# A change to a kernel

A Trainium2 kernel in raw Bass. Each change is traced through the code before it is run; then its result is given, and at the end why.

## The inputs

From the reference program:

~~~python
kernel_name = 'mk_adaln_d1_jaxref_r8_09df8c'
~~~

The reference program's inputs, by name, type and shape:

~~~text
L0_attn_x: float32 [32, 256, 128]
L0_attn_wq: float32 [128, 128]
L0_attn_wk: float32 [128, 128]
L0_attn_wv: float32 [128, 128]
L0_attn_wgq: float32 [128, 64]
L0_attn_wgk: float32 [128, 64]
L0_attn_wgv: float32 [128, 64]
L0_attn_r_out_w: float32 [64, 128]
L0_attn_gate_local_w: float32 [16, 8]
L0_attn_gate_remote_w: float32 [16, 8]
L0_attn_w_out: float32 [128, 128]
L0_ffn_gate_w1: float32 [128, 128]
L0_ffn_gate_b1: float32 [128]
L0_ffn_gate_w2: float32 [8, 128]
L0_ffn_gate_b2: float32 [8]
L0_ffn_W1: float32 [512, 128]
L0_ffn_b1: float32 [512]
L0_ffn_W2: float32 [128, 512]
L0_ffn_b2: float32 [128]
L0_ffn_TW1: float32 [8, 512, 128]
L0_ffn_Tb1: float32 [8, 512]
L0_ffn_TW2: float32 [8, 128, 512]
L0_ffn_Tb2: float32 [8, 128]
L0_c: float32 [32, 128]
L0_wmod: float32 [128, 768]
~~~

## The kernel

This version passes the check below. Parts that the changes do not touch are left out, as marked.

~~~python
from contextlib import ExitStack
import numpy as np
import concourse.bass as bass
from concourse import mybir
F32 = mybir.dt.float32
BF16 = mybir.dt.bfloat16
ALU = mybir.AluOpType
ACT = mybir.ActivationFunctionType
AX = mybir.AxisListType
P = 128
D = 128
H, HD = 16, 8
LH = 8
W = 32
NL = 64
E = 8
HALF = 2 * W
BIG = 1e30
def adaln_block(nc, ins, out):
    x_d = ins["L0_attn_x"]
    B, S, _ = x_d.shape
    F = ins["L0_ffn_W1"].shape[0]
    T = S // P
    NB = S // W
    BT = P // W
    POOL = S // NL
    G = H // 4
    LG = LH // 4
    J = P // E
    GB = 8
    NG = B // GB
# ... lines 32 to 38 stand in the diff
        def sem(name):
            return ctx.enter_context(nc.semaphore(name))
        SB = [ctx.enter_context(nc.psum_tensor(f"SB{k}", [P, 512], F32)) for k in range(4)]
        WB = [ctx.enter_context(nc.psum_tensor(f"WB{k}", [P, 512], F32)) for k in range(4)]
        wq, wk = sb("wq", [P, D]), sb("wk", [P, D])
        wv = sb("wv", [P, D])
        wgq, wgk = sb("wgq", [P, NL]), sb("wgk", [P, NL])
        wgv = sb("wgv", [P, NL])
        r_out = sb("r_out", [P, T, D])
        w_out_half = sb("w_out_half", [P, D])
# ... lines 49 to 53 left out
        PT = sb("PT", [P, G * 2 * S + 2 * P])
        PT_sum = sb("PT_sum", [P, G, S])
        wmod = PT[:, 0:6 * D]
        W1 = PT[:, 6 * D:6 * D + F].rearrange("p (c h) -> p c h", c=F // P)
        W2 = PT[:, 6 * D + F:6 * D + 2 * F]
        gate_w1, gate_w2, ga_row = (PT[0:n, 6 * D + 2 * F + k * P:6 * D + 2 * F + (k + 1) * P]
                                    for k, n in enumerate((P, E, B)))
        gate_col = sb("gate_col", [P, 2])
        gate_w1T, gate_w2T = sb("gate_w1T", [P, D]), sb("gate_w2T", [P, E])
        gate_b1, gate_b2 = sb("gate_b1", [P, 1]), sb("gate_b2", [E, 1])
        b1_col, b2_col = sb("b1_col", [P, FC]), sb("b2_col", [P, 1])
        tb1, tb2 = sb("tb1", [E, F]), sb("tb2", [E, D])
        W1T, W2T = sb("W1T", [P, F]), sb("W2T", [P, FC, D])
        TW1 = sb("TW1", [P, F // J, D])
        TW2 = sb("TW2", [P, D // J, F])
# ... lines 69 to 78 stand in the diff
        wait_carrier = sb("wait_carrier", [1, 1])
        minus_half, eps_row = sb("minus_half", [P, T]), sb("eps_row", [P, T])
        siluT = sb("siluT", [P, B])
        saT, ca1T, sbT, cb1T, gbT = (sb(n, [P, B]) for n in ("saT", "ca1T", "sbT", "cb1T", "gbT"))
        GA = sb("GA", [P, B * D])
# ... lines 84 to 86 left out
        st_a, st_d = sb("st_a", [P, T, 6]), sb("st_d", [P, T, 6])
        mv_a, mv_d = sb("mv_a", [P, T, 2]), sb("mv_d", [P, T, 2])
        ve_a, ve_d = sb("ve_a", [P, T]), sb("ve_d", [P, T])
        rstd_a, rstd_d = sb("rstd_a", [P, T]), sb("rstd_d", [P, T])
        xn_a, xn_d = sb("xn_a", [P, T, D]), sb("xn_d", [P, T, D])
        hT, hpT = sb("hT", [P, S]), sb("hpT", [P, NL])
# ... lines 93 to 98 left out
        GQT, GKT = sb("GQT", [P, S]), sb("GKT", [NL, NL])
        GKBD = sb("GKBD", [P, LH, NL])
        V_rows = sb("V_rows", [P, T, D])
        VBD = sb("VBD", [P, NB, 4, HD * G])
        GVBD = sb("GVBD", [P, 2, LG, W])
# ... lines 104 to 112 stand in the diff
        gT = sb("gT", [E, B])
        e_rows = sb("e_rows", [E, E, J])
        Gd = sb("Gd", [P, NG * J * GB])
# ... lines 116 to 122 stand in the diff
         wqT_ready, attn_w_ready, gate_w_done, gate_w_ready, masks_ready, wT_done, wT_ready) = (sem(n) for n in (
             "mod_loaded", "attn_loaded", "w_loaded", "tw_loaded", "x_loaded", "mask_ready", "zeros_ready",
             "head_ready", "silu_exp", "silu_ready", "siluT_done", "siluT_ready", "mod_done", "mod_ready",
             "ga_ready", "ga_stored", "ga_loaded", "wqT_done", "wqT_ready", "attn_w_ready", "gate_w_done",
             "gate_w_ready", "masks_ready", "wT_done", "wT_ready"))
        (stat_a, aggr_a, eps_a, rstd_a_s, xn_a_s, xT_done, hT_ready, hp_ready, qk_done, qt_ready, km_ready,
         k_ready, pts_ready, gqk_done, gq_ready, gkbd_ready) = (sem(n) for n in (
             "stat_a", "aggr_a", "eps_a", "rstd_a_s", "xn_a_s", "xT_done", "hT_ready", "hp_ready", "qk_done",
             "qt_ready", "km_ready", "k_ready", "pts_ready", "gqk_done", "gq_ready", "gkbd_ready"))
        (s_ready, mx_ready, s_sub, p_ready, gv_done, gvbd_ready, v_done, vrows_ready, v_stored, vbd_loaded,
         ls_ready, lmx_ready,
         ls_sub, pl_ready, gates_done, tg_ready) = (sem(n) for n in (
# ... lines 135 to 144 stand in the diff
                             "hid_done", "hid_summed"))
# ... lines 146 to 151 stand in the diff
                ap = ap.unsqueeze(a)
            return ap.to_broadcast(shape)
        def at_least(eng, s, value):
            if not isinstance(value, int) or value > 0:
                eng.wait_ge(s, value)
        def bank_free(eng, it, *users):
            for lag, s, per, n in users:
                b = it - lag
                if isinstance(it, int) and not 0 <= b < B:
                    continue
                at_least(eng, s, per * b + n)
                return
        def pipeline(eng, step, after=None):
            for it in range(4):
                step(it)
# ... lines 167 to 174 left out
        def has(it, lag):
            return not isinstance(it, int) or 0 <= it - lag < B
# ... lines 177 to 201 left out
        def _(sp):
            def load_x(b):
                sp.dma_start(x_all[:, bass.ds(b * S, S)].rearrange("p (t d) -> p t d", t=T),
                             x_d[bass.ds(b, 1)].rearrange("b (t p) d -> p (b t) d", p=P)).then_inc(x_loaded, 16)
            def load(weights, loaded):
                for dst, src in weights:
                    sp.dma_start(dst[:] if not isinstance(dst, bass.AP) else dst, src).then_inc(loaded, 16)
# ... lines 209 to 211 left out
            def step(it):
                if has(it, 0):
                    sp.wait_ge(x_loaded, 16 * (it + 1))
                    if not isinstance(it, int) or it + 1 < B:
                        load_x(it + 1)
# ... lines 217 to 227 stand in the diff
            step(1)
            step(2)
            with sp.Fori(3, B - 1) as it:
# ... lines 231 to 236 stand in the diff
                    sp.dma_start(out[bass.ds(g * GB + j, 1)].rearrange("b (t p) d -> p (b t) d", p=P),
                                 o_sb[j % 2][:].rearrange("p (t d) -> p t d", t=T)).then_inc(stored[j % 2], 16)
            for k in range(2):
                sp.wait_ge(stored[k], 16 * B // 2)
        @block.gpsimd
        def _(pool):
# ... lines 243 to 248 left out
            nc.gpsimd.memset(r_out[:], 0.0).then_inc(zeros_ready, 1)
# ... lines 250 to 253 left out
            nc.gpsimd.memset(VBD[:], 0.0).then_inc(pv_done, 1)
# ... lines 255 to 259 left out
            def inv_std(b, aggr, mv, ve, eps, rstd, rstd_s):
                pool.wait_ge(aggr, T * (b + 1))
                nc.gpsimd.tensor_tensor(ve[:], mv[:, :, 1], eps_row[:], ALU.add).then_inc(eps, 1)
                pool.wait_ge(eps, b + 1)
                nc.gpsimd.tensor_tensor(rstd[:], ve[:], minus_half[:], ALU.pow).then_inc(rstd_s, 1)
            def step(it):
                if has(it, 1):
                    b = it - 1
                    pool.wait_ge(k_ready, b + 1)
                    nc.gpsimd.tensor_tensor(KM[:, :, W:KW], bc(K_ch[:], [P, 4, S], 1), bc(bd_scale[:], [P, 4, S], 2), ALU.mult
                                            ).then_inc(km_ready, 1)
                if has(it, 0):
                    inv_std(it, aggr_a, mv_a, ve_a, eps_a, rstd_a, rstd_a_s)
                if has(it, 4):
                    inv_std(it - 4, aggr_d, mv_d, ve_d, eps_d, rstd_d, rstd_d_s)
                if has(it, 2):
                    b = it - 2
                    both = PT[:, 0:G * 2 * S].rearrange("p (g k s) -> p g k s", g=G, k=2)
                    for i in range(2):
                        pool.wait_ge(pt_copied, 4 * b + 2 * (i + 1))
                        pair = slice(2 * i, 2 * i + 2)
                        nc.gpsimd.tensor_tensor(PT_sum[:, pair, :], both[:, pair, 0, :], both[:, pair, 1, :], ALU.add
                                                ).then_inc(pts_ready, 1)
                if has(it, 1):
                    b = it - 1
                    pool.wait_ge(gq_ready, 2 * (b + 1))
                    nc.gpsimd.tensor_tensor(GKBD[0:NL], bc(GKT[:], [NL, LH, NL], 1),
                                            bc(head[0:NL, 0:LH], [NL, LH, NL], 2), ALU.mult).then_inc(gkbd_ready, 1)
                if has(it, 3):
                    b = it - 3
                    pool.wait_ge(yga_ready, b + 1)
                    xb = x_all[:, bass.ds(b * S, S)]
                    nc.gpsimd.tensor_tensor(xb, xb, y_ga[:], ALU.add).then_inc(x1_ready, 1)
                if has(it, 2):
                    b = it - 2
                    pool.wait_ge(ag_ready, b + 1)
                    pool.wait_ge(remg_ready, b + 1)
                    at_least(pool, y_done, b)
                    nc.gpsimd.tensor_tensor(attT[:], a_gated[:], rem_g[:], ALU.add).then_inc(att_ready, 1)
            def after(it):
                if it == 0:
                    pool.wait_ge(head_ready, 1)
                if it == 1:
# ... lines 303 to 305 left out
                    pool.dma_start(GA[:], bc(ga_dram.rearrange("b d -> (b d)"), [P, B * D], 0)).then_inc(ga_loaded, 16)
# ... lines 307 to 311 left out
        def _(act):
            act.wait_ge(mod_loaded, N_MOD)
            nc.scalar.activation(silu_a[:], c_rows[:], ACT.Exp, scale=-1.0).then_inc(silu_exp, 1)
            act.wait_ge(siluT_done, 1)
            nc.scalar.copy(siluT[:], WB[1][:, 0:B]).then_inc(siluT_ready, 1)
# ... lines 317 to 319 left out
            def step(it):
                if has(it, 1):
# ... lines 322 to 324 left out
                    nc.scalar.copy(K_ch[:], WB[0][:, S:2 * S]).then_inc(k_ready, 1)
                    nc.scalar.copy(QT[:], WB[0][:, 0:S]).then_inc(qt_ready, 1)
                if has(it, 2):
                    probs(it - 2, 1)
                if has(it, 1):
                    act.wait_ge(gqk_done, b + 1)
                    nc.scalar.activation(GQT[0:NL], WB[1][0:NL, 0:S], ACT.Copy, scale=SCALE / POOL).then_inc(gq_ready, 1)
                    nc.scalar.copy(GKT[:], WB[1][0:NL, S:S + NL]).then_inc(gq_ready, 1)
                if has(it, 2):
                    probs(it - 2, 2)
                if has(it, 1):
# ... lines 336 to 338 left out
                    nc.scalar.copy(V_rows[:].rearrange("p t n -> p (t n)"), WB[3][:, 0:T * D]).then_inc(vrows_ready, 1)
                if has(it, 2):
                    probs(it - 2, 3)
                if has(it, 2):
# ... lines 343 to 345 left out
                    act.wait_ge(lpt_done, 2 * b + 1)
                    nc.scalar.copy(PL[:, :, 0:S].rearrange("p g (t s) -> p t g s", t=T),
                                   WB[0][:].rearrange("p (t g s) -> p t g s", t=T, g=LG)).then_inc(lpt_copied, 1)
                    act.wait_ge(lpt_done, 2 * b + 2)
                    nc.scalar.copy(PL[:, :, S:S + P],
                                   WB[1][:, 0:2 * P].rearrange("p (g s) -> p g s", g=LG)).then_inc(lpt_copied, 1)
                    for q in range(4):
                        act.wait_ge(pt_done, 4 * b + (q + 1))
                        nc.scalar.copy(PT[:, q * 2 * S:(q + 1) * 2 * S], SB[q][:]).then_inc(pt_copied, 1)
                if has(it, 4):
                    b = it - 4
                    act.wait_ge(x2T_done, b + 1)
                    nc.scalar.activation(h2T[:, bass.ds(b * S, S)], SB[0][:, 0:S], ACT.Identity,
                                         scale=cb1T[:, bass.ds(b, 1)], bias=sbT[:, bass.ds(b, 1)]).then_inc(h2T_ready, 1)
                    act.wait_ge(hid_done, b + 1)
                    nc.scalar.activation(SB[1][:, 0:S], SB[1][:, 0:S], ACT.Relu, bias=gate_b1[:],
                                         accum_out=hsum[:, bass.ds(b, 1)]).then_inc(hid_summed, 1)
                if has(it, 0):
                    act.wait_ge(xT_done, it + 1)
                    at_least(act, hp_ready, it)
                    if isinstance(it, int) and it == 0:
                        act.wait_ge(mod_ready, 4)
                    nc.scalar.activation(hT[:], SB[0][:, 0:S], ACT.Identity, scale=ca1T[:, bass.ds(it, 1)],
                                         bias=saT[:, bass.ds(it, 1)]).then_inc(hT_ready, 1)
                if has(it, 1):
                    b = it - 1
                    for t, pl in ((0, PlA), (1, PlB)):
# ... lines 373 to 391 stand in the diff
                    act.wait_ge(wT_done, 2)
                    nc.scalar.copy(W2T[:].rearrange("p c h -> p (c h)"), WB[3][:]).then_inc(wT_ready, 1)
                    act.wait_ge(wT_done, 3)
                    nc.scalar.copy(gate_w1T[:], WB[3][:, 0:P]).then_inc(wT_ready, 1)
                    nc.scalar.copy(gate_w2T[:], WB[3][:, P:P + E]).then_inc(wT_ready, 1)
            pipeline(act, step, after)
# ... lines 398 to 407 left out
        def _(dve):
            n = [0]
            chain = sem("setup_chain")
            def beside(ins_):
                n[0] += 1
                ins_.then_inc(chain, 1)
            def then(ins_):
                beside(ins_)
                dve.wait_ge(chain, n[0])
# ... lines 417 to 419 left out
            nc.vector.tensor_tensor(silu_b[:], silu_c[:], c_rows[:], ALU.mult).then_inc(silu_ready, 1)
# ... lines 421 to 426 left out
            def modulation():
                dve.wait_ge(mod_done, 1)
                for dst, k, add in ((saT, 0, 0.0), (ca1T, 1, 1.0), (sbT, 2, 0.0), (cb1T, 3, 1.0)):
                    nc.vector.tensor_scalar(dst[:], WB[0][:, k * B:(k + 1) * B], add, None, ALU.add).then_inc(mod_ready, 1)
            def stats(src, st, stat, mv, aggr, b):
                for t in range(T):
                    nc.vector.bn_stats(st[:, t, :], src[:, t * D:(t + 1) * D]).then_inc(stat, 1)
                dve.wait_ge(stat, T * (b + 1))
# ... lines 435 to 446 left out
            def lowered(b, k):
                dve.wait_ge(mx_ready, 4 * b + (k + 1))
                at_least(dve, pt_done, 4 * b + (k - 3))
                nc.vector.tensor_tensor(Pr[:, k, :].rearrange("p (w h c) -> p h w c", w=2, h=8),
                                        SB[k][:].rearrange("p (h w c) -> p h w c", w=2, h=8),
                                        bc(mx[:, k, :], [P, 8, 2, W], 2, 2), ALU.subtract).then_inc(s_sub, 1)
# ... lines 453 to 457 left out
            def latent_lowered(b, t, pl, m):
                dve.wait_ge(lmx_ready, 2 * b + (t + 1))
                at_least(dve, lpt_done, 2 * b)
                nc.vector.tensor_tensor(pl[:].rearrange("p k (h n) -> p h k n", n=W),
                                        WB[1 - t][:, 0:LH * m].rearrange("p (h k n) -> p h k n", h=LH, n=W),
                                        bc(lmx[:, t, :], [P, LH, m // W, W], 2, 2), ALU.subtract).then_inc(ls_sub, 1)
            def output_times_ga(b):
                dve.wait_ge(y_done, b + 1)
# ... lines 466 to 468 left out
                nc.vector.tensor_tensor(y_ga[:].rearrange("p (t d) -> p t d", t=T),
                                        WB[3][:, 0:S].rearrange("p (t d) -> p t d", t=T),
                                        bc(GA[:, bass.ds(b * D, D)], [P, T, D], 1), ALU.mult).then_inc(yga_ready, 1)
            def step(it):
# ... lines 473 to 481 left out
                if has(it, 0):
                    dve.wait_ge(rstd_a_s, it + 1)
                    at_least(dve, xT_done, it)
# ... lines 485 to 487 left out
                if has(it, 4):
                    b = it - 4
                    dve.wait_ge(rstd_d_s, b + 1)
                    at_least(dve, x2T_done, b)
                    normed(x_all[:, bass.ds(b * S, S)], mv_d, rstd_d, xn_d, xn_d_s)
# ... lines 493 to 502 stand in the diff
                    at_least(dve, lpv_done, b)
                    nc.vector.tensor_tensor(GVBD[:].rearrange("p k g (h d) -> p (k g) h d", h=4),
                                            bc(WB[1][:, 0:2 * LG * HD].rearrange("p (n d) -> p n d", d=HD), [P, 2 * LG, 4, HD], 2),
                                            bc(pool_bd[:].rearrange("p (h d) -> p h d", h=4), [P, 2 * LG, 4, HD], 1),
                                            ALU.mult).then_inc(gvbd_ready, 1)
                if has(it, 3) and not tail:
                    output_times_ga(it - 3)
# ... lines 510 to 536 stand in the diff
                        if k < 3:
                            maximum(b, k + 1)
                        lowered(b, k)
            def mixed_rows(g, m):
                dve.wait_ge(mix_done, g * 16 + (m + 1))
                psum = (WB if m < 8 else SB)[m % 4][:].rearrange("p (r b) -> p r b", b=GB)
                if m < 8:
                    dst = mW1[:, :, m * 64:(m + 1) * 64].rearrange("p b r -> p r b")
                    base = W1T[:, m * 64:(m + 1) * 64]
                else:
                    c, half = divmod(m - 8, 2)
                    dst = mW2[:, c, :, half * 64:half * 64 + 64].rearrange("p b r -> p r b")
                    base = W2T[:, c, half * 64:half * 64 + 64]
                nc.vector.tensor_tensor(dst, psum, bc(base, [P, 64, GB], 2), ALU.add).then_inc(mixed, 1)
            def experts(g0, g1, done):
# ... lines 552 to 561 stand in the diff
                                            bc(jmask[:], [P, J, GB], 2), ALU.mult).then_inc(g_ready, 1)
                dve.wait_ge(g_done, done + 3)
                for c in range(FC):
                    nc.vector.tensor_scalar(mb1T[:, c, cols], biases[:, c * n_b:(c + 1) * n_b], b1_col[:, c:c + 1], None,
                                            ALU.add).then_inc(g_ready, 1)
                then(nc.vector.tensor_scalar(mb2T[:, cols], biases[:, FC * n_b:(FC + 1) * n_b], b2_col[:], None, ALU.add))
                nc.vector.tensor_tensor(gmb2T[:, cols], mb2T[:, cols], gbT[:, cols], ALU.mult).then_inc(g_ready, 1)
            def after(it):
# ... lines 570 to 575 left out
                if it == 0:
                    dve.wait_ge(attn_loaded, N_ATTN)
                    beside(nc.vector.tensor_copy(wv[:].rearrange("p (h d g) -> p g h d", h=4, d=HD),
                                               wv_in[:].rearrange("p (g h d) -> p g h d", g=G, h=4)))
                    then(nc.vector.tensor_tensor(gate_cols[:, 0:2 * H].rearrange("p (k h) -> p k h", k=2), bc(head[:], [P, 2, H], 1),
                                                 bc(gate_col[:], [P, 2, H], 2), ALU.mult))
                    nc.vector.tensor_scalar(w_out_half[:], w_out[:], 0.5, None, ALU.mult).then_inc(attn_w_ready, 1)
                    for g, sign, size, dst in ((WB[2][0:B, 0:D], ga_sign, ga_abs, ga_row), (WB[2][:, P:P + B], gb_sign, gb_abs, gbT)):
                        then(nc.vector.tensor_scalar(sign[:], g, 0.0, 2.0, ALU.is_ge, ALU.mult))
                        then(nc.vector.scalar_tensor_tensor(size[:], sign[:], -1.0, g, ALU.add, ALU.mult))
                        then(nc.vector.tensor_scalar(size[:], size[:], 0.25, None, ALU.max))
                        then(nc.vector.scalar_tensor_tensor(dst[:], sign[:], -1.0, size[:], ALU.add, ALU.mult))
                    nc.vector.memset(wait_carrier[:], 0.0).then_inc(ga_ready, 1)
# ... lines 589 to 594 stand in the diff
                    beside(nc.vector.tensor_scalar(win_bf[:, 0:W], cur[:], -BIG, None, ALU.mult))
                    beside(nc.vector.tensor_scalar(win_bf[:, W:HALF], cur[:], 1.0, BIG, ALU.subtract, ALU.mult))
                    beside(nc.vector.memset(win_bf[:, HALF:HALF + W], -BIG))
                    beside(nc.vector.memset(KM[:, :, 0:W], 0.0))
                    then(nc.vector.tensor_reduce(one_row[:], ident[:].rearrange("p (k c) -> p c k", k=4), AX.X, ALU.add))
                    beside(nc.vector.tensor_copy(row_sel[:].rearrange("p (k c) -> p k c", k=4), bc(one_row[:], [P, 4, W], 1)))
                    beside(nc.vector.tensor_copy(GQT[NL:P, :].rearrange("p (n k) -> p n k", k=POOL), bc(ident[NL:P, NL:P], [NL, NL, POOL], 2)))
                    beside(nc.vector.tensor_scalar(GKBD[NL:P], bc(tri[NL:P, NL:P], [NL, LH, NL], 1), 1.0, BIG, ALU.subtract, ALU.mult))
                    beside(nc.vector.tensor_copy(e_rows[:], bc(ident[0:E, 0:E], [E, E, J], 2)))
                    then(nc.vector.tensor_reduce(jmask[:], ident[:].rearrange("p (e j) -> p j e", j=J), AX.X, ALU.add))
                    nc.vector.memset(wait_carrier[:], 0.0).then_inc(masks_ready, 1)
            pipeline(dve, step, after)
            def out_row(g, j):
# ... lines 608 to 610 left out
                nc.vector.tensor_tensor(o_sb[j % 2][:], SB[2 + j % 2][:, 0:S], x_all[:, bass.ds((g * GB + j) * S, S)],
                                        ALU.add).then_inc(o_ready, 1)
            def group(g, last):
                for m in range(8, 16):
                    mixed_rows(g, m)
                for j in range(GB):
# ... lines 617 to 619 left out
                    nc.vector.tensor_scalar(fT[j % 2][:], SB[j % 2][:, 0:S], gbT[:, bass.ds(g * GB + j, 1)],
                                            gmb2T[:, bass.ds(g * GB + j, 1)], ALU.mult, ALU.add).then_inc(fT_ready, 1)
# ... lines 622 to 634 left out
        def _(pe):
            mm = nc.tensor.matmul
# ... lines 637 to 643 left out
            mm(WB[2][0:B, 0:D], siluT[:], wmod[:, 2 * D:3 * D], start=True, stop=True).then_inc(mod_done, 1)
# ... lines 645 to 681 left out
            def projections(it):
                b = it - 1
                pe.wait_ge(hT_ready, b + 1)
                bank_free(pe, it, (2, ls_sub, 2, 2))
                mm(WB[0][:, S:2 * S], wk[:], hT[:], start=True, stop=True)
                mm(WB[0][:, 0:S], wq[:], hT[:], start=True, stop=True).then_inc(qk_done, 1)
                pe.wait_ge(hp_ready, b + 1)
                bank_free(pe, it, (2, ls_sub, 2, 1))
                mm(WB[1][0:NL, 0:S], wgq[:], hT[:], start=True, stop=True)
                mm(WB[1][0:NL, S:S + NL], wgk[:], hpT[:], start=True, stop=True).then_inc(gqk_done, 1)
                bank_free(pe, it, (3, remg_ready, 1, 1), (2, vrows_ready, 1, 1))
# ... lines 693 to 695 left out
                    pe.wait_ge(wT_ready, 4)
                for t in range(T):
                    last = mm(WB[3][:, t * D:(t + 1) * D], hT[:, t * P:(t + 1) * P], wv[:], start=True, stop=True)
                last.then_inc(v_done, 1)
# ... lines 700 to 708 stand in the diff
                pe.wait_ge(qt_ready, b + 1)
# ... lines 710 to 716 stand in the diff
                for g in range(G):
                    rows = slice(W * g, W * g + W)
                    mm(SB[g][:].rearrange("p (n j) -> p n j", j=HALF), row_sel[rows, :],
                       bc(win_bf[rows, 0:HALF], [W, 8, HALF], 1), start=True, stop=False, skip_group_check=True)
                for g in range(G):
                    rows = slice(W * g, W * g + W)
                    mm(SB[g][0:W, 0:4 * HALF].rearrange("p (h j) -> p h j", h=4)[:, :, 0:W], row_sel[rows, 0:W],
                       bc(win_bf[rows, HALF:HALF + W], [W, 4, W], 1), start=False, stop=False, skip_group_check=True)
                for t in range(T):
                    for q in range(BT):
                        blk = BT * t + q
                        for g in range(G):
                            rows = slice(W * g, W * g + W)
                            last = mm(SB[g][W * q:W * q + W, 4 * HALF * t:4 * HALF * (t + 1)].rearrange("p (h j) -> p h j", h=4),
                                      QT[rows, W * blk:W * blk + W], KM[rows, :, W * blk:W * blk + HALF],
                                      start=False, stop=True, skip_group_check=True)
                            if blk == NB - 1:
                                last.then_inc(s_ready, 1)
            def probs_T(it):
                b = it - 2
                for q in range(4):
                    pe.wait_ge(p_ready, 4 * b + (q + 1))
                    for k in range(4):
                        before, t = divmod(k, 2)
                        o = (1 - before) * S + t * P
                        last = nc.tensor.transpose(SB[q][:, k * P:(k + 1) * P], Pr[:, q, o:o + P], ident[:])
                    last.then_inc(pt_done, 1)
            def latent_T(it):
                b = it - 2
                pe.wait_ge(pl_ready, 2 * (b + 1))
                bank_free(pe, it, (1, qt_ready, 1, 1))
                for g in range(LG):
                    nc.tensor.transpose(WB[0][:, g * P:(g + 1) * P], PlA[:, 0, g * P:(g + 1) * P], ident[:])
                for g in range(LG):
                    last = nc.tensor.transpose(WB[0][:, (2 + g) * P:(3 + g) * P], PlB[:, 0, g * P:(g + 1) * P], ident[:])
                last.then_inc(lpt_done, 1)
                bank_free(pe, it, (1, gq_ready, 2, 2))
                for g in range(LG):
                    last = nc.tensor.transpose(WB[1][:, g * P:(g + 1) * P], PlB[:, 1, g * P:(g + 1) * P], ident[:])
                last.then_inc(lpt_done, 1)
            def values(it):
# ... lines 758 to 790 stand in the diff
                wgv_h = wgv[:].rearrange("p (g h d) -> p g h d", g=LG, h=4)
                for k in range(2):
                    for h in range(4):
                        last = mm(WB[1][W * h:W * h + W, k * 16:(k + 1) * 16].rearrange("p (g d) -> p g d", g=LG),
                                  hpT[:, k * W:(k + 1) * W], wgv_h[:, :, h, :], start=True, stop=True)
                last.then_inc(gv_done, 1)
            def latent_scores(it):
# ... lines 798 to 800 left out
                for t, m in ((0, W), (1, NL)):
                    if t == 0:
                        pe.wait_ge(gvbd_ready, b + 1)
                    else:
                        bank_free(pe, it, (2, remn_ready, 1, 1), (1, qt_ready, 1, 1))
                    mm(WB[1 - t][:, 0:8 * m].rearrange("p (h j) -> p h j", h=8), GQT[:, t * P:(t + 1) * P],
                       GKBD[:, :, 0:m], start=True, stop=True).then_inc(ls_ready, 1)
            def step(it):
# ... lines 809 to 816 left out
                if has(it, 3):
                    b = it - 3
                    pe.wait_ge(att_ready, b + 1)
                    bank_free(pe, it, (1, vrows_ready, 1, 1))
                    for t in range(T):
                        last = mm(WB[3][:, t * P:(t + 1) * P], attT[:, t * P:(t + 1) * P], w_out_half[:], start=True,
                                  stop=True)
                    last.then_inc(y_done, 1)
                if has(it, 4):
                    pe.wait_ge(xn_d_s, T * (it - 4 + 1))
                    bank_free(pe, it, (2, pt_copied, 4, 1), (5, h2T_ready, 1, 1))
                    for t in range(T):
                        last = nc.tensor.transpose(SB[0][:, t * P:(t + 1) * P], xn_d[:, t, :], ident[:])
# ... lines 830 to 840 stand in the diff
                if has(it, 4):
                    b = it - 4
                    pe.wait_ge(h2T_ready, b + 1)
                    bank_free(pe, it, (2, pt_copied, 4, 2), (5, hid_summed, 1, 1))
                    mm(SB[1][:, 0:S], gate_w1T[:], h2T[:, bass.ds(b * S, S)], start=True, stop=True
                       ).then_inc(hid_done, 1)
                if has(it, 0):
                    pe.wait_ge(xn_a_s, T * (it + 1))
                    bank_free(pe, it, (4, h2T_ready, 1, 1), (2, pt_copied, 4, 1), (1, hT_ready, 1, 1))
# ... lines 850 to 855 stand in the diff
            def experts(g0, g1, ready):
# ... lines 857 to 868 stand in the diff
                    mm(biases[:, c * n_b:(c + 1) * n_b], tb1[:, c * P:(c + 1) * P], gT[:, cols], start=True, stop=True)
                mm(biases[:, FC * n_b:(FC + 1) * n_b], tb2[:], gT[:, cols], start=True, stop=True).then_inc(g_done, 1)
            def after(it):
                if it == B + 1:
                    pe.wait_ge(tg_ready, B)
                    experts(0, 1, 0)
                if it == B + 2:
                    pe.wait_ge(tw_loaded, N_TW)
                    pe.wait_ge(g_ready, N_G0)
                    pe.wait_ge(yga_ready, B)
# ... lines 879 to 887 left out
                if it == 0:
                    pe.wait_ge(attn_loaded, N_ATTN)
                    nc.tensor.transpose(SB[1][:, 0:D], wq[:], ident[:]).then_inc(wqT_done, 1)
                    pe.wait_ge(wqT_ready, 1)
                    pe.wait_ge(attn_w_ready, 1)
                    mm(SB[2][:, 0:2 * H], wqT, gate_cols[:, 0:2 * H], start=True, stop=True).then_inc(gate_w_done, 1)
                if it == 1:
                    pe.wait_ge(w_loaded, N_W)
                    pe.wait_ge(vrows_ready, 1)
# ... lines 897 to 905 left out
                    nc.tensor.transpose(WB[3][:, P:P + E], gate_w2, ident[0:E, 0:E]).then_inc(wT_done, 1)
# ... lines 907 to 953 left out
~~~

## The check

Each version is built for the chip and then run in the instruction-level simulator with its race detector on. The run must end, and the outputs must be finite and agree with the reference within bounds. A version can fail by a data race, a semaphore race, a deadlock, NaN or inf, wrong values, a read of memory that it has not written, or a refusal by the build. The simulator fills memory that was never written with NaN and refuses most reads of bytes that still belong to an earlier tile.

## Change 1, to the kernel above

~~~diff
--- before.py
+++ after.py
@@ -32,7 +32,9 @@
     FC = F // P
     KW = S + W
     SCALE = float(HD) ** -0.5
+    CQ = S // 4
     N_VBD = 16 * 4
+    N_X = 16 * 4
     with ExitStack() as ctx:
         def sb(name, shape, dt=F32):
             return ctx.enter_context(nc.sbuf_tensor(name, shape, dt))
@@ -69,10 +71,11 @@
         ident = sb("ident", [P, P])
         quad = sb("quad", [P, 4])
         ones_bd = sb("ones_bd", [P, W])
+        quadG, quadL = sb("quadG", [P, G, W]), sb("quadL", [P, LG, W])
         pool_bd = sb("pool_bd", [P, W])
         head = sb("head", [P, H])
         jmask = sb("jmask", [P, J])
-        gate_w = sb("gate_w", [P, 2, D])
+        gate_w = sb("gate_w", [P, 2 * H])
         cur = sb("cur", [P, W])
         win_bf = sb("win_bf", [P, HALF + W], BF16)
         row_sel = sb("row_sel", [P, P], BF16)
@@ -104,9 +107,10 @@
         mx, lmx = sb("mx", [P, 4, 8]), sb("lmx", [P, T, LH])
         PlA, PlB = sb("PlA", [P, 1, LH * W]), sb("PlB", [P, 2, LH * W])
         PL = sb("PL", [P, LG, S + P])
-        tg = sb("tg", [P, 2, S])
-        rden, a_loc, a_gated = sb("rden", [P, S]), sb("a_loc", [P, S]), sb("a_gated", [P, S])
-        rlden, rem_n = sb("rlden", [P, P]), sb("rem_n", [P, P])
+        tg_c, den_c, lat_c = sb("tg_c", [P, CQ]), sb("den_c", [P, CQ]), sb("lat_c", [P, CQ])
+        loc_c = sb("loc_c", [P, CQ])
+        tg_x, loc_x, a_gated = sb("tg_x", [P, S]), sb("loc_x", [P, S]), sb("a_gated", [P, S])
+        lat_x, rem_n = sb("lat_x", [P, P]), sb("rem_n", [P, P])
         rem_g = sb("rem_g", [P, S])
         attT = sb("attT", [P, S])
         y_ga = sb("y_ga", [P, S])
@@ -116,7 +120,7 @@
         mb1T, mb2T, gmb2T = sb("mb1T", [P, FC, B]), sb("mb2T", [P, B]), sb("gmb2T", [P, B])
         mW2 = GA[:].rearrange("p (c b h) -> p c b h", c=FC, b=GB)
         u = [Pr[:, 2 * k:2 * k + 2, :].rearrange("p a (c s) -> p (a c) s", s=S) for k in range(2)]
-        fT = [rden, a_loc]
+        fT = [loc_x, tg_x]
         o_sb = [attT, y_ga]
         (mod_loaded, attn_loaded, w_loaded, tw_loaded, x_loaded, mask_ready, zeros_ready, head_ready, silu_exp,
          silu_ready, siluT_done, siluT_ready, mod_done, mod_ready, ga_ready, ga_stored, ga_loaded, wqT_done,
@@ -135,10 +139,10 @@
              "s_ready", "mx_ready", "s_sub", "p_ready", "gv_done", "gvbd_ready", "v_done", "vrows_ready", "v_stored",
              "vbd_loaded",
              "ls_ready", "lmx_ready", "ls_sub", "pl_ready", "gates_done", "tg_ready"))
-        (pt_done, pt_copied, lpt_done, lpt_copied, pv_done, rden_ready, a_ready, ag_ready, lpv_done, rlden_ready,
+        (pt_done, pt_copied, lpt_done, lpt_copied, pv_done, den_ready, loc_ready, ag_ready, lpv_done, lat_ready,
          remn_ready, rem_done, remg_ready, att_ready, y_done, yga_ready, x1_ready) = (sem(n) for n in (
-             "pt_done", "pt_copied", "lpt_done", "lpt_copied", "pv_done", "rden_ready", "a_ready", "ag_ready",
-             "lpv_done", "rlden_ready", "remn_ready", "rem_done", "remg_ready", "att_ready", "y_done",
+             "pt_done", "pt_copied", "lpt_done", "lpt_copied", "pv_done", "den_ready", "loc_ready", "ag_ready",
+             "lpv_done", "lat_ready", "remn_ready", "rem_done", "remg_ready", "att_ready", "y_done",
              "yga_ready", "x1_ready"))
         (stat_d, aggr_d, eps_d, rstd_d_s, xn_d_s, x2T_done, h2T_ready, hid_done, hid_summed) = (
             sem(n) for n in ("stat_d", "aggr_d", "eps_d", "rstd_d_s", "xn_d_s", "x2T_done", "h2T_ready",
@@ -146,6 +150,7 @@
         (g_done, g_ready, mix_done, mixed, ffn1_done, gelu_done, ffn2_done, fT_ready, fin_done, o_ready) = (
             sem(n) for n in ("g_done", "g_ready", "mix_done", "mixed", "ffn1_done", "gelu_done", "ffn2_done",
                              "fT_ready", "fin_done", "o_ready"))
+        tgx_loaded, locx_loaded, latx_loaded = (sem(n) for n in ("tgx_loaded", "locx_loaded", "latx_loaded"))
         stored = [sem(f"stored{k}") for k in range(2)]
         def bc(ap, shape, *axes):
             for a in axes:
@@ -217,11 +222,34 @@
                 if has(it, 1):
                     sp.wait_ge(vrows_ready, it)
                     sp.dma_start(v_dram.rearrange("(t p) h n -> p t (h n)", p=P), V_rows[:]).then_inc(v_stored, 16)
+                if has(it, 2):
+                    b = it - 2
+                    sp.wait_ge(lat_ready, b + 1)
+                    at_least(sp, remn_ready, b)
+                    for c in range(4):
+                        t, n = divmod(c, 2)
+                        sp.dma_start(lat_x[NL * t:NL * t + NL, n * CQ:(n + 1) * CQ],
+                                     bc(lat_c[W * c:W * c + LH, :], [LH, HD, CQ], 1)).then_inc(latx_loaded, 16)
+                if has(it, 1):
                     sp.wait_ge(v_stored, 16 * it)
                     sp.wait_ge(pv_done, it)
                     for h in range(4):
                         sp.dma_start(VBD[W * h:W * h + W, :, h, :], v_dram[:, h, :].rearrange("(k c) n -> c k n", c=W)
                                      ).then_inc(vbd_loaded, 16)
+                if has(it, 2):
+                    b = it - 2
+                    sp.wait_ge(loc_ready, b + 1)
+                    at_least(sp, ag_ready, b)
+                    for c in range(4):
+                        sp.dma_start(loc_x[:, c * CQ:(c + 1) * CQ], bc(loc_c[W * c:W * c + H, :], [H, HD, CQ], 1)
+                                     ).then_inc(locx_loaded, 16)
+                if has(it, 1):
+                    b = it - 1
+                    sp.wait_ge(tg_ready, b + 1)
+                    at_least(sp, remg_ready, b)
+                    for c in range(4):
+                        sp.dma_start(tg_x[:, c * CQ:(c + 1) * CQ], bc(tg_c[W * c + H:W * c + 2 * H, :], [H, HD, CQ], 1)
+                                     ).then_inc(tgx_loaded, 16)
             step(0)
             sp.wait_ge(zeros_ready, 1)
             load(rest_w, w_loaded)
@@ -231,6 +259,7 @@
                 step(it)
             step(B - 1)
             step(B)
+            step(B + 1)
             with sp.Fori(0, NG) as g:
                 for j in range(GB):
                     sp.wait_ge(o_ready, g * GB + (j + 1))
@@ -373,19 +402,16 @@
                         act.wait_ge(ls_sub, 2 * b + (t + 1))
                         nc.scalar.activation(pl[:], pl[:], ACT.Exp).then_inc(pl_ready, 1)
                     act.wait_ge(gates_done, b + 1)
-                    at_least(act, ag_ready, b)
-                    at_least(act, remg_ready, b)
-                    nc.scalar.activation(tg[:].rearrange("p k s -> p (k s)"), WB[2][:], ACT.Tanh, scale=0.5
-                                         ).then_inc(tg_ready, 1)
+                    at_least(act, loc_ready, b)
+                    at_least(act, tgx_loaded, N_X * b)
+                    nc.scalar.activation(tg_c[:], WB[2][:, S:S + CQ], ACT.Tanh, scale=0.5).then_inc(tg_ready, 1)
                     probs(b, 0)
             def after(it):
                 if it == 0:
                     act.wait_ge(wqT_done, 1)
                     nc.scalar.copy(wqT, SB[1][:, 0:D]).then_inc(wqT_ready, 1)
                     act.wait_ge(gate_w_done, 1)
-                    for k in range(2):
-                        nc.scalar.copy(gate_w[:, k, :].rearrange("p (h d) -> p h d", d=HD),
-                                       bc(SB[2][:, k * H:(k + 1) * H], [P, H, HD], 2)).then_inc(gate_w_ready, 1)
+                    nc.scalar.copy(gate_w[:], SB[2][:, 0:2 * H]).then_inc(gate_w_ready, 1)
                 if it == 1:
                     act.wait_ge(wT_done, 1)
                     nc.scalar.copy(W1T[:], WB[3][:]).then_inc(wT_ready, 1)
@@ -493,10 +519,8 @@
                 if has(it, 2):
                     b = it - 2
                     dve.wait_ge(lpv_done, b + 1)
-                    nc.vector.reciprocal(rlden[:], WB[0][:, P:2 * P]).then_inc(rlden_ready, 1)
-                    dve.wait_ge(rlden_ready, b + 1)
-                    at_least(dve, rem_done, b)
-                    nc.vector.tensor_tensor(rem_n[:], WB[0][:, 0:P], rlden[:], ALU.mult).then_inc(remn_ready, 1)
+                    at_least(dve, latx_loaded, N_X * b)
+                    nc.vector.reciprocal(lat_c[:], WB[0][:, P:P + CQ]).then_inc(lat_ready, 1)
                 if has(it, 1):
                     b = it - 1
                     dve.wait_ge(gv_done, b + 1)
@@ -510,27 +534,34 @@
                 if has(it, 2):
                     b = it - 2
                     dve.wait_ge(pv_done, b + 2)
-                    nc.vector.reciprocal(rden[:], SB[2][:, S:2 * S]).then_inc(rden_ready, 1)
-                    dve.wait_ge(rden_ready, b + 1)
-                    nc.vector.tensor_tensor(a_loc[:], SB[2][:, 0:S], rden[:], ALU.mult).then_inc(a_ready, 1)
+                    nc.vector.reciprocal(den_c[:], WB[2][:, S + CQ:S + 2 * CQ]).then_inc(den_ready, 1)
+                    dve.wait_ge(den_ready, b + 1)
+                    dve.wait_ge(tg_ready, b + 1)
+                    at_least(dve, locx_loaded, N_X * b)
+                    nc.vector.scalar_tensor_tensor(loc_c[:], tg_c[:], 1.0, den_c[:], ALU.add, ALU.mult).then_inc(loc_ready, 1)
+                    dve.wait_ge(latx_loaded, N_X * (b + 1))
+                    at_least(dve, rem_done, b)
+                    nc.vector.tensor_tensor(rem_n[:], WB[0][:, 0:P], lat_x[:], ALU.mult).then_inc(remn_ready, 1)
                 if has(it, 0):
                     dve.wait_ge(hT_ready, it + 1)
                     nc.vector.tensor_reduce(hpT[:], hT[:].rearrange("p (n k) -> p n k", k=POOL), AX.X, ALU.add
                                             ).then_inc(hp_ready, 1)
-                if has(it, 2):
-                    b = it - 2
-                    dve.wait_ge(a_ready, b + 1)
-                    dve.wait_ge(tg_ready, b + 1)
-                    at_least(dve, att_ready, b)
-                    nc.vector.scalar_tensor_tensor(a_gated[:], tg[:, 0, :], 1.0, a_loc[:], ALU.add, ALU.mult).then_inc(ag_ready, 1)
-                    dve.wait_ge(rem_done, b + 1)
-                    nc.vector.scalar_tensor_tensor(rem_g[:], tg[:, 1, :], 1.0, WB[3][:, 0:S], ALU.add, ALU.mult
-                                                   ).then_inc(remg_ready, 1)
                 if has(it, 1):
                     b = it - 1
                     for t, pl, m in latent_tiles:
                         latent_maximum(b, t, m)
                     latent_lowered(b, *latent_tiles[0])
+                if has(it, 2):
+                    b = it - 2
+                    dve.wait_ge(locx_loaded, N_X * (b + 1))
+                    at_least(dve, att_ready, b)
+                    nc.vector.tensor_tensor(a_gated[:], WB[2][:, 0:S], loc_x[:], ALU.mult).then_inc(ag_ready, 1)
+                    dve.wait_ge(rem_done, b + 1)
+                    dve.wait_ge(tgx_loaded, N_X * (b + 1))
+                    nc.vector.scalar_tensor_tensor(rem_g[:], tg_x[:], 1.0, WB[3][:, 0:S], ALU.add, ALU.mult
+                                                   ).then_inc(remg_ready, 1)
+                if has(it, 1):
+                    b = it - 1
                     maximum(b, 0)
                     latent_lowered(b, *latent_tiles[1])
                     for k in range(4):
@@ -552,10 +583,11 @@
                 cols = slice(g0 * GB, g1 * GB)
                 n_b = (g1 - g0) * GB
                 dve.wait_ge(g_done, done + 1)
-                nc.vector.tensor_scalar(gT[:, cols], WB[2][0:E, 0:n_b] if g0 == 0 else SB[0][0:E, 0:n_b], 1.0 / S,
+                bank = WB[2][:, S + 2 * CQ:] if g0 == 0 else SB[0][:]
+                nc.vector.tensor_scalar(gT[:, cols], bank[0:E, 0:n_b], 1.0 / S,
                                         gate_b2[:], ALU.mult, ALU.add).then_inc(g_ready, 1)
                 dve.wait_ge(g_done, done + 2)
-                rows, biases = (WB[2], SB[3]) if g0 == 0 else (SB[1], SB[2])
+                rows, biases = (WB[2][:, S + 2 * CQ:], SB[3]) if g0 == 0 else (SB[1], SB[2])
                 for g in range(g0, g1):
                     nc.vector.tensor_tensor(Gd[:, g * J * GB:(g + 1) * J * GB].rearrange("p (j b) -> p j b", j=J),
                                             bc(rows[:, (g - g0) * GB:(g - g0 + 1) * GB], [P, J, GB], 1),
@@ -589,6 +621,14 @@
                     dve.wait_ge(mask_ready, 6)
                     then(nc.vector.tensor_copy(ones_bd[:].rearrange("p (h d) -> p h d", h=4), bc(quad[:], [P, 4, HD], 2)))
                     then(nc.vector.tensor_scalar(pool_bd[:], ones_bd[:], 1.0 / POOL, None, ALU.mult))
+                    beside(nc.vector.memset(quadG[:], 0.0))
+                    then(nc.vector.memset(quadL[:], 0.0))
+                    for g in range(G):
+                        beside(nc.vector.tensor_copy(quadG[:, g, :].rearrange("p (k r) -> p k r", k=2)[:, :, 4 * g:4 * g + 4],
+                                                     bc(quad[:], [P, 2, 4], 1)))
+                    for g in range(LG):
+                        beside(nc.vector.tensor_copy(quadL[:, g, :].rearrange("p (k r) -> p k r", k=4)[:, :, 4 * g:4 * g + 4],
+                                                     bc(quad[:], [P, 4, 4], 1)))
                     then(nc.vector.tensor_tensor(tri4[:].rearrange("p (k c) -> p k c", k=4), tri[:].rearrange("p (k c) -> p k c", k=4),
                                                  bc(quad[:], [P, 4, W], 2), ALU.mult))
                     then(nc.vector.tensor_reduce(cur[:], tri4[:].rearrange("p (k c) -> p c k", k=4), AX.X, ALU.add))
@@ -700,9 +740,9 @@
                 bank_free(pe, it, (2, tg_ready, 1, 1))
                 if isinstance(it, int) and it == 1:
                     pe.wait_ge(ga_ready, 1)
-                    pe.wait_ge(gate_w_ready, 2)
-                for k in range(2):
-                    last = mm(WB[2][:, k * S:(k + 1) * S], gate_w[:, k, :], hT[:], start=True, stop=True)
+                    pe.wait_ge(gate_w_ready, 1)
+                for c in range(4):
+                    last = mm(WB[2][W * c:W * c + W, S:S + CQ], gate_w[:], hT[:, c * CQ:(c + 1) * CQ], start=True, stop=True)
                 last.then_inc(gates_done, 1)
             def scores(it):
                 b = it - 1
@@ -710,7 +750,7 @@
                 pe.wait_ge(km_ready, b + 1)
                 bank_free(pe, it, (0, hT_ready, 1, 1), (4, h2T_ready, 1, 1))
                 bank_free(pe, it, (4, hid_summed, 1, 1), (2, pt_copied, 4, 2))
-                bank_free(pe, it, (2, a_ready, 1, 1))
+                bank_free(pe, it, (2, pt_copied, 4, 3))
                 bank_free(pe, it, (2, pt_copied, 4, 4))
                 if isinstance(it, int) and it == 1:
                     pe.wait_ge(masks_ready, 1)
@@ -758,33 +798,40 @@
                 b = it - 2
                 pe.wait_ge(pt_copied, 4 * (b + 1))
                 pe.wait_ge(vbd_loaded, N_VBD * (b + 1))
+                bank_free(pe, it, (3, ag_ready, 1, 1))
                 for kb in range(NB):
                     for g in range(G):
                         o = g * 2 * S + kb * W
                         if kb < NB - 1:
                             pt = PT[:, o:o + 2 * (S + W)].rearrange("p (k s) -> p k s", k=2)[:, :, 0:W]
-                            dst = SB[2][W * g:W * g + W, kb * W:kb * W + HALF].rearrange("p (k s) -> p k s", k=2)
+                            dst = WB[2][W * g:W * g + W, kb * W:kb * W + HALF].rearrange("p (k s) -> p k s", k=2)
                         else:
-                            pt, dst = PT[:, o:o + W], SB[2][W * g:W * g + W, kb * W:kb * W + W]
+                            pt, dst = PT[:, o:o + W], WB[2][W * g:W * g + W, kb * W:kb * W + W]
                         mm(dst, VBD[:, kb].rearrange("p h (d g) -> p g (h d)", g=G)[:, g, :], pt, start=(kb == 0),
                            stop=(kb == NB - 1), skip_group_check=True)
                 pe.wait_ge(pts_ready, T * (b + 1))
                 for g in range(G):
-                    last = mm(SB[2][W * g:W * g + W, S:2 * S], ones_bd[:], PT_sum[:, g, :], start=False, stop=True,
-                              skip_group_check=True)
+                    for c in range(4):
+                        last = mm(WB[2][W * c:W * c + W, S + CQ:S + 2 * CQ], quadG[:, g, :], PT_sum[:, g, c * CQ:(c + 1) * CQ],
+                                  start=False, stop=(g == G - 1), skip_group_check=True)
                 last.then_inc(pv_done, 1)
             def latent_values(it):
                 b = it - 2
                 pe.wait_ge(lpt_copied, 2 * (b + 1))
                 pe.wait_ge(gvbd_ready, b + 1)
-                for den in range(2):
-                    for k in range(2):
-                        for t in range(k, T):
-                            for g in range(LG):
-                                q = (LG * t + g) * W
-                                last = mm(WB[0][q:q + W, den * P:(den + 1) * P], ones_bd[:] if den else GVBD[:, k, g, :],
-                                          PL[:, g, (t + k) * P:(t + k + 1) * P], start=(den == 0 and k == 0),
-                                          stop=(k == t), skip_group_check=True)
+                for k in range(2):
+                    for t in range(k, T):
+                        for g in range(LG):
+                            q = (LG * t + g) * W
+                            mm(WB[0][q:q + W, 0:P], GVBD[:, k, g, :], PL[:, g, (t + k) * P:(t + k + 1) * P],
+                               start=(k == 0), stop=(k == t), skip_group_check=True)
+                for k in range(2):
+                    for g in range(LG):
+                        for t in range(T - 1, k - 1, -1):
+                            for n in range(2):
+                                q, o = (2 * t + n) * W, (t + k) * P + n * CQ
+                                last = mm(WB[0][q:q + W, P:P + CQ], quadL[:, g, :], PL[:, g, o:o + CQ], start=False,
+                                          stop=(k == t and g == LG - 1), skip_group_check=True)
                 last.then_inc(lpv_done, 1)
             def latent_value_rows(it):
                 bank_free(pe, it, (2, lpt_copied, 2, 2), (1, gq_ready, 2, 2))
@@ -830,11 +877,6 @@
                     last.then_inc(x2T_done, 1)
                 if has(it, 2):
                     values(it)
-                    pe.wait_ge(remn_ready, it - 2 + 1)
-                    bank_free(pe, it, (3, yga_ready, 1, 1), (1, vrows_ready, 1, 1))
-                    for t in range(T):
-                        last = mm(WB[3][:, t * P:(t + 1) * P], r_out[:, t, :], rem_n[:], start=True, stop=True)
-                    last.then_inc(rem_done, 1)
                 if isinstance(it, int) and it == B + 3:
                     for m in range(2, 4):
                         mix(0, m)
@@ -850,6 +892,12 @@
                     for t in range(T):
                         last = nc.tensor.transpose(SB[0][:, t * P:(t + 1) * P], xn_a[:, t, :], ident[:])
                     last.then_inc(xT_done, 1)
+                if has(it, 2):
+                    pe.wait_ge(remn_ready, it - 2 + 1)
+                    bank_free(pe, it, (3, yga_ready, 1, 1), (1, vrows_ready, 1, 1))
+                    for t in range(T):
+                        last = mm(WB[3][:, t * P:(t + 1) * P], r_out[:, t, :], rem_n[:], start=True, stop=True)
+                    last.then_inc(rem_done, 1)
                 if has(it, 1):
                     latent_scores(it)
                     scores(it)
@@ -857,12 +905,12 @@
                 cols = slice(g0 * GB, g1 * GB)
                 n_b = (g1 - g0) * GB
                 pe.wait_ge(hid_summed, g1 * GB)
-                bank = WB[2] if g0 == 0 else SB[0]
+                bank = WB[2][:, S + 2 * CQ:] if g0 == 0 else SB[0][:]
                 mm(bank[0:E, 0:n_b], gate_w2T[:], hsum[:, cols], start=True, stop=True).then_inc(g_done, 1)
                 if g1 == NG:
                     ffn1(0, 0)
                 pe.wait_ge(g_ready, ready + 1)
-                rows, biases = (WB[2], SB[3]) if g0 == 0 else (SB[1], SB[2])
+                rows, biases = (WB[2][:, S + 2 * CQ:], SB[3]) if g0 == 0 else (SB[1], SB[2])
                 mm(rows[:, 0:n_b], e_rows[:].rearrange("e k j -> e (k j)"), gT[:, cols], start=True, stop=True
                    ).then_inc(g_done, 1)
                 for c in range(FC):
~~~

### Trace

1. Hunks in order.
- Constants `CQ = S // 4`, `N_X = 64`.
- New `quadG`, `quadL`; `gate_w` shrinks to [P, 32].
- `tg`, `rden`, `a_loc`, `rlden` give way to `tg_c`, `den_c`, `lat_c`, `loc_c`, `tg_x`, `loc_x`, `lat_x`; `fT = [loc_x, tg_x]`.
- Semaphores `den_ready`, `loc_ready`, `lat_ready`, `tgx_loaded`, `locx_loaded`, `latx_loaded`.
- SP: three groups of four broadcasting SBUF-to-SBUF DMAs; `step(B + 1)` added.
- ACT: Tanh reads `WB[2][:, S:S + CQ]`, waits changed; one `gate_w` copy.
- DVE: reciprocals into `lat_c`, `den_c`; `loc_c`, `rem_n`; `a_gated` and `rem_g` moved later; `experts` columns; `quadG`/`quadL` setup.
- PE: gates into `WB[2]` quadrants; the `scores` wait; `values` moves from `SB[2]` to `WB[2]`; latent denominators; the `r_out` matmul moved; `experts` columns.

2. Sizes. The old Tanh read all 512 columns of `WB[2]` as `[2, S]`, so S = 256, T = 2, CQ = 64, NB = 8, G = 4, LG = 2. `WB[2]` is one 2 KiB bank. It now holds values in columns 0:256, gates in 256:320, denominators in 320:384 and expert data from 384. The Trainium skill, PSUM page, states two rules used below. Two engines on one bank and quadrant collide even at disjoint columns. A first matmul clears the written-bits, not the data, of the whole bank on the quadrants it writes.

3. Step order. On PE the printed tail of `step` runs y, x2T, `values(it)`, hid, xT, rem, `latent_scores`, `scores`. The lines calling `projections`, `probs_T`, `latent_T` and `latent_values` (809 to 816) are left out and stand before it. ACT's Tanh for b = it−1 comes at the end of ACT's step, after the `pt_copied` copies, the `hT` activation and the `pl` exps.

4. Accumulation bits in `WB[2]`. In `values`, kb = 0 has `start=True` for each g, so all four quadrants are cleared. The denominator matmuls use `start=False`: g = 0 overwrites columns 320:384 and g = 1..3 add. The gate data of b = it−1 in 256:320 survives, as only bits are cleared. In `WB[0]`, k = 0 clears four quadrants (q = 0, 32, 64, 96). The `quadL` matmuls at k = 0, g = 0 cover q = 64, 96, 0, 32 and overwrite, and later ones add. The sums are sound.

5. Does PE's `values` collide with ACT's Tanh? Take it = 2. `values(2)` needs `pt_copied >= 4`, which ACT raises in step 2, after Tanh(b=0) of step 1. The gate matmuls of that step waited `tg_ready >= 1` through `bank_free(pe, it, (2, tg_ready, 1, 1))`. Tanh(b=1) waits `at_least(act, loc_ready, b)` = 1. DVE raises that after `pv_done >= 2` and `den_ready`, so `values(2)` and the `den_c` read are complete. Closed by `loc_ready`.

6. Does Tanh collide with DVE's `a_gated` read? At it = 2 DVE runs `loc_c` (loc_ready = 1), `rem_n`, `hpT`, `latent_maximum`, `latent_lowered(1, tile 0)`, and then waits `locx_loaded >= 64` and reads `WB[2][:, 0:S]`. Tanh(b=1) waits on `ls_sub >= 3` and `>= 4`, `gates_done >= 2`, `loc_ready >= 1` and `tgx_loaded >= 64`. The removed `at_least(act, ag_ready, b)` suggests a gap. However, `ls_sub` = 4 comes from `latent_lowered(b, *latent_tiles[1])`, which DVE executes after `a_gated` and `rem_g` in the same step. The Trainium skill, PSUM page, gives the VectorE queue as strict FIFO, and `rem_g` and `maximum` lie in between. The Tanh therefore follows the read. At it = B−1 the same chain holds. At it = B+1 there is no Tanh.

7. Do the gate matmuls collide with the `a_gated` read? At it = 3 the gate matmuls write `WB[2][.., 256:320]` and wait only `tg_ready >= 2`, which is Tanh(b=1). By step 6 that Tanh follows `a_gated`(b=0). Just before, `bank_free(pe, it, (3, remg_ready, 1, 1), ...)` waits `remg_ready >= 1`, which DVE raises after `a_gated`(0). `a_gated`(b=1) needs `loc_ready` = 2, hence `pv_done >= 3`, which follows these matmuls in PE program order. Two routes close this. `values(3)` adds `ag_ready >= 1` explicitly.

8. Is there a deadlock around SP? At it = 2 SP runs: the x load, V store, lat DMAs (`lat_ready >= 1`), VBD loads (`pv_done >= 2`, from `values(2)`, which needs `vbd_loaded >= 64` issued at it = 1), loc DMAs (`loc_ready >= 1`), tg DMAs (`tg_ready >= 2`, `remg_ready >= 1`).
- `loc_ready` = 1 needs `tg_ready >= 1`, from ACT step 1.
- `remg_ready` = 1 needs `tgx_loaded >= 64` (SP it = 1) and `rem_done >= 1`.
- The rem matmul waits `remn_ready >= 1`. It follows xT, which needs `xn_a_s`, raised early in DVE's step. DVE's `hT_ready` wait comes after `rem_n` and depends only on xT.
- `latent_scores` (t = 0) follows rem and feeds `latent_maximum`, which precedes `a_gated`.
- SP at it = 3 first waits `x_loaded`, already issued.

No cycle appears. `step(B + 1)` supplies b = B−1, so `locx_loaded` and `latx_loaded` reach 64·B.

9. DMA semaphores. Each group is four DMAs of 16, and every wait is a multiple of 64. Group b+1 issues only after `remn_ready`, `ag_ready` or `remg_ready` reach b+1, and each of those follows a wait for 64(b+1). The groups never overlap. Overwrites of `lat_c`, `loc_c` and `tg_c` wait for `latx_loaded`, `locx_loaded` and `tgx_loaded` at `N_X * b`. `den_c`(b+1) follows `loc_c`(b) through `values`, which waits `ag_ready >= b+1`.

10. DMA operands. The source is `[H, HD, CQ]` with partitions in dim 0, a zero step and then a contiguous run. The destination has 128 partitions × 64, giving 8192 elements on both sides, and the latent case 64 × 64 against 8·8·64. The Trainium skill, DMA page, allows a repeating source and requires partitions from dim 0 only, which holds here. The builder's shape check is left unseen.

11. Values. Denominator row r of quadrant c gets `quadG[p, g, 16k + 4g + j] = quad[p, j]`, the sum for head 4g+j over query chunk c. All 32 rows are filled, so the reciprocal stays finite. Gate rows 0:16 are the local gates and 16:32 the remote ones. `loc_x` partition 8·head + d matches the values row 32g + 8h + d. `quadL` fills columns 8k + 4g + j, all 32. Chunk c = 2t + n goes to `lat_x[64t:64t+64, 64n:]`, matching rows (2t+g)·32. `quadG`/`quadL` are zeroed with a chain wait and covered by `masks_ready`.

12. `SB[2]` and `experts`. `scores` now waits `pt_copied` 4b+3, the copy of `SB[2]`; the next line waits 4b+4. `experts(0, 1, 0)` runs at it = B+1 and writes `WB[2]` from column 384. `values(B+1)` is complete in PE order. DVE's `den_c` and `a_gated` reads for b = B−1 belong to step B+1. If `after(B+1)` follows that step on PE, the rem matmul waited `remn_ready >= B`, which covers `den_c` but not `a_gated`. The printed waits are `tg_ready >= B` and `hid_summed >= 8`, both already met, and none names `ag_ready`. PE's write to `WB[2][0:E, 384:392]`, quadrant 0, can therefore overlap DVE's read of `WB[2][:, 0:S]`. That read is delayed by the `locx_loaded` round trip. In the old code DVE read nothing in `WB[2]` at that point. If `after` precedes the step instead, the pair to check is `values(B+1)` writing the bank against DVE's `experts` reading it, with no `g_ready` wait in `values`. The placement of `after` lies in omitted lines.

13. Weighing. The steady-state loop is ordered, the counts balance and the values agree. The remaining fault is the unordered pair in bank `WB[2]` at it = B+1: the PE expert matmuls against DVE's `a_gated` read, disjoint in columns but in the same bank and quadrant. The forecast is a PSUM bank conflict reported as a data race. A pass remains possible if the check compares bytes only.

Verdict before the run: it fails with a data race (chance of passing: 36 in 100).

### Result

The version failed with a data race.

~~~text
PsumBankConflict: PSUM bank conflict (core 0): DVE READ(WB2) and the earlier PE WRITE(WB2) both use PSUM bank 6, partitions 0-31, and nothing orders them: the earlier instruction is PE instruction #5036 and engine DVE is only synchronized with PE instructions through #5032.
Prior Instruction I-2976 :  PE Matmult wait:S[hid_summed]>=8 out=[dt.float32@WB2_set+384:[[512, 8], [1, 8]]] in=[dt.float32@hsum_set:[[32, 128], [1, 8]], dt.float32@gate_w2T_set:[[8, 128], [1, 8]]] start_tensor_calc=True stop_tensor_calc=True tile_size=(128, 32) tile_position=(0, 0)  update:S[g_done]++1
Current Instruction I-1549 : DVE TensorTensor wait:S[att_ready]>=31 out=[dt.float32@a_gated_set:[[256, 128], [1, 256]]] in=[dt.float32@WB2_set:[[512, 128], [1, 256]], dt.float32@loc_x_set:[[256, 128], [1, 256]]] op=AluOpType.mult  update:S[ag_ready]++1
~~~

## Trying a fix

Step 12 found this pair: PE #5036, the `hid_summed>=8` matmul at `WB2` column 384, against DVE's last `a_gated` read (`att_ready>=31`), with DVE synchronized only through #5032. PE must wait for `ag_ready` at `B` before `experts(0, 1, 0)`; its later `WB[2]` write follows `g_ready`.

~~~diff
--- before.py
+++ after.py
@@ -920,4 +920,5 @@
                 if it == B + 1:
                     pe.wait_ge(tg_ready, B)
+                    pe.wait_ge(ag_ready, B)
                     experts(0, 1, 0)
                 if it == B + 2:
~~~

The last `a_gated` raises `ag_ready` to `B`, so the expert matmul now follows that read. The read needs `pv_done`, the `loc_x` DMAs of `step(B + 1)` and `att_ready >= B - 1`, none of which needs the expert matmuls, so no cycle appears. The steady loop ran to its last block without a report. The remaining risk is a later fault in the tail, where `loc_x` and `tg_x` are reused as `fT`, or wrong values. Chance of passing: 86 in 100.

The patched version passed the check.

The run confirms the cure: PE is held until the read of the bank is done, and no later fault showed in the tail; it was not run on a chip. The patch gives up the overlap of the first expert matmul with DVE's last `a_gated`. The wait could equally stand before that `mm` in `experts`, under `g0 == 0`. The later `WB[2]` write of `experts` stands behind the same wait in PE's program order, so it follows that read as well.

## Why change 1 failed

The rule is the first one cited in step 2, from the Trainium skill's PSUM page: two engines on one bank and quadrant collide even at disjoint columns.

The original kernel also wrote expert data into `WB[2]`, but `a_gated` came from SBUF then, and `tg_ready >= B` covered the bank's last reader, the Tanh. On a chip, an overlap raises `PSUM_COLLISION` and can corrupt the read (not run).

The trace in hindsight. The forecast was right, and step 12 decided it.

Step 7 holds against the printed waits. Step 8 was wrong to say that `hT_ready` depends only on xT: the `hT` activation also waits `at_least(act, hp_ready, it)` and stands behind ACT's earlier waits in the step. The slip had no bearing on the reported fault.

The result settles two doubts: for two engines in one PSUM bank the check judges by bank and quadrant, not by bytes, and the DMA operands of step 10 build. Steps 3, 7 and 12 rested on left-out lines for the order within PE's step and the placement of `after`. The patched version settles the latter for PE: had `after(B + 1)` preceded the step, its wait for `ag_ready` at `B` would have blocked `values(B+1)`, which that count needs. The alternative pair in step 12 therefore does not arise.

To carry over. When a change packs unrelated results into different columns of one PSUM bank, list every engine access to that bank and quadrant, including prologue and tail hooks, and find the waits, direct or through other engines, that order each cross-engine pair; disjoint columns give no protection.
